# A change to a kernel

A Trainium2 kernel in raw Bass. Each change is traced through the code before it is run; then its result is given, and at the end why.

## The inputs

From the reference program:

~~~python
kernel_name = 'mk_adj_resnorm_d1_adj_r2_b3974e'
_drawn_inputs = setup_inputs
def setup_inputs(seed: int=0):
    np.random.seed(seed)
    _w = jnp.asarray
    def _rec_inputs():
        import jax
        import jax.numpy as jnp
        _gk = jax.random.key(seed)
        x = -0.0002928 + 1 * jax.random.normal(jax.random.fold_in(_gk, 1), (2048, 512), jnp.float32)
        _w = (1.0 + jnp.arange(2048, dtype=jnp.float32)) ** (-0.5)
        _w = _w / _w.mean()
        _pij = jnp.clip(0.00195312 * _w[:, None] * _w[None, :], 0.0, 1.0)
        _a = jax.random.uniform(jax.random.fold_in(_gk, 2), (2048, 2048)) < _pij
        _af = _a.astype(jnp.float32)
        adj = _af
        return (x, adj)
    x, adj = _rec_inputs()
    def _L0_gnn_setup():
        import jax, jax.numpy as jnp
        import numpy as np
        N = 2048
        D_IN = 512
        H = 16
        DH = D_IN // H
        ALPHA = 0.2
        MASK_VAL = -65500.0
        key = jax.random.key(seed)
        ks = jax.random.split(key, 7)
        x = jax.random.normal(ks[0], (N, D_IN), dtype=jnp.float32)
        adj = jax.random.randint(ks[1], (N, N), 0, 2).astype(jnp.float32)
        s = 1.0 / np.sqrt(D_IN)
        W_seq = jax.random.normal(ks[2], (D_IN, D_IN), dtype=jnp.float32) * s
        a1 = jax.random.normal(ks[3], (DH,), dtype=jnp.float32) / np.sqrt(DH)
        a2 = jax.random.normal(ks[4], (DH,), dtype=jnp.float32) / np.sqrt(DH)
        W_out = jax.random.normal(ks[5], (D_IN, D_IN), dtype=jnp.float32) * s
        b_out = jax.random.normal(ks[6], (D_IN,), dtype=jnp.float32) * 0.01
        return {'x': x, 'adj': adj, 'W_seq': W_seq, 'a1': a1, 'a2': a2, 'W_out': W_out, 'b_out': b_out}
    _L0_gnn_all = _L0_gnn_setup()
    _L0_gnn_in = {k: v for k, v in _L0_gnn_all.items() if k in ('W_seq', 'a1', 'a2', 'W_out', 'b_out')}
    del _L0_gnn_all
    return {'x': x, 'adj': adj, 'L0_gnn_W_seq': _L0_gnn_in['W_seq'], 'L0_gnn_a1': _L0_gnn_in['a1'], 'L0_gnn_a2': _L0_gnn_in['a2'], 'L0_gnn_W_out': _L0_gnn_in['W_out'], 'L0_gnn_b_out': _L0_gnn_in['b_out']}
def setup_inputs(seed=0):
    import zlib
    import numpy as np
    out = dict(_drawn_inputs(seed))
    spreads = {}
    factors = {'L0_gnn_b_out': 7.183}
    for name, (base, spread) in spreads.items():
        noise = np.random.default_rng([zlib.crc32(name.encode()), seed]).standard_normal(out[name].shape)
        drawn = base * np.exp(spread * noise) if base else spread * noise
        out[name] = jnp.asarray(drawn.astype(out[name].dtype))
    for name, factor in factors.items():
        out[name] = (out[name] * factor).astype(out[name].dtype)
    return out
~~~

## The kernel

This version passes the check below. Parts that the changes do not touch are left out, as marked.

~~~python
from contextlib import ExitStack
import concourse.bass as bass
from concourse import mybir
F32 = mybir.dt.float32
F16 = mybir.dt.float16
U32 = mybir.dt.uint32
I8 = mybir.dt.int8
F8 = mybir.dt.float8e4
ALU = mybir.AluOpType
ACT = mybir.ActivationFunctionType
AX = mybir.AxisListType
P = 128
N, D, H, DH = 2048, 512, 16, 32
NT = N // P
KT = D // P
SLOPE = 0.2
EPS = 1e-5
HW = DH + 1
VW = 2 * HW
LO = (2.0 ** 11, 1.0)
TOP = 2.0 ** 13
TINY = 2.0 ** -100
EDGE = 56.0
BASE = 64.0
RING = NT
GRP = 4
GROUPS = H // GRP
ITB = 3
BANKS = -(-NT // ITB)
BW = ITB * HW
FULL = NT // ITB * ITB
XS, STAGE = 6, 4
FIVE, SIX, SEVEN = (1, 4, 7, 10, 13), (1, 4, 6, 9, 11, 14), (1, 3, 6, 8, 10, 12, 14)
DVE_TILES = (SIX, SIX, SEVEN, SEVEN, SIX, SIX, SIX, FIVE, SIX, SIX, SIX, FIVE, SIX, SEVEN, SEVEN, SEVEN)
MID, MID_AT = (0,) + (2,) * (H - 1), 7
ROUNDS = (4, 4, 4, 4, 4, 4, 4, 4, 4, 4, 4, 4, 5, 5, 6, 0)
SPLITS = ((1, 2, 3), (4,), (5,), (6,), (7,), (8,), (9,), (10,), (11,), (12,), (13,), (14,), (15,), (), (), ())
SUMS_AT = (None, 1) + (4,) * (H - 2)
VALUES_AT = ((0, 5, 10),) + ((1,),) * (H - 1)
HIGH_AT = ((3, 8, 13),) + ((6,),) * (H - 1)
LOW_AT = ((5, 10, 14),) + ((9,),) * (H - 1)
ADJ_SUMS_AT = 6
FINISH_AT = (11, 12, 13)
LAST = 6
def round_range(h):
    first = sum(ROUNDS[:h])
    return range(first, first + ROUNDS[h])
def dve_count(h, jt):
    return sum(len(DVE_TILES[k]) for k in range(h)) + sum(j in DVE_TILES[h] for j in range(jt + 1))
def act_count(h, jt):
    return NT * h + jt + 1 - dve_count(h, jt)
def gat_kernel(nc, x, adj, W_seq, a1, a2, W_out, b_out, out):
    with ExitStack() as ctx:
        def sb(name, shape, dt):
            return ctx.enter_context(nc.sbuf_tensor(name, shape, dt))
        def sem(name):
            return ctx.enter_context(nc.semaphore(name))
        adj8 = sb("adj8", [P, NT, N], I8)
        Vp = sb("Vp", [P, H, NT, 2, VW], F16)
        acc = sb("acc", [P, NT, H * HW], F32)
        abc = sb("abc", [P, 2, N], F32)
        tring = sb("tring", [P, RING, N], I8)
        low = sb("low", [P, 2, NT * HW], F32)
        cab = sb("cab", [P, GRP, 2, NT * HW], F32)
        ab = sb("ab", [P, NT, 2 * H], F32)
        Es = sb("Es", [P, NT, 2, H], F32)
        xp = sb("xp", [P, NT, 2, HW], F32)
        vsc = sb("vsc", [P, H], F32)
        seq = acc[:].rearrange("p t (h c) -> p t h c", c=HW)
        rows = abc[:].rearrange("p r n -> p (r n)")
        xs = rows[:, 0:XS * D].rearrange("p (r n) -> p r n", r=XS)
        xT = rows[:, XS * D:(XS + 2) * D].rearrange("p (r n) -> p r n", r=2)
        aT = abc[0:H, 1, :]
        half = D // 2
        WC = half + H
        flat = Vp[:].rearrange("p h t s c -> p (h t s c)")
        HV = NT * 2 * VW
        stage = flat[:, 0:2 * STAGE * N].bitcast(F32).rearrange("p (r n) -> p r n", r=STAGE)
        Wx = flat[:, 12 * HV:].bitcast(F32)[:, 0:2 * KT * WC].rearrange("p (k s c) -> p k s c", k=KT, s=2)
# ... lines 80 to 82 left out
        ones, mx, diag, mcol = misc[:, 0:P], misc[:, 128:160], misc[:, 160:192], misc[:, 192:193]
        Mb, vinv = misc[:, 196:196 + 2 * H], misc[:, 228:228 + H]
        idf = misc[:, 372:372 + P]
        E = tring[:, NT - 1, :].bitcast(F32).rearrange("p (t s h) -> p t s h", t=NT, s=2)
# ... lines 87 to 90 left out
        a12 = adj8[:, 0, 0:8 * DH].bitcast(F32)
# ... lines 92 to 94 left out
        def pair(k):
            return free[:, 2 * k * D:2 * (k + 1) * D].rearrange("p (r n) -> p r n", r=2)
        xr, hT, zt, et, yt, ot = (pair(k) for k in range(6))
        HID = 4
# ... lines 99 to 106 left out
        sums = ctx.enter_context(nc.psum_tensor("sums", [P, BANKS, 512], F32))
        bank = [sums[:, k, :] for k in range(BANKS)]
        bank += [ctx.enter_context(nc.psum_tensor(f"bank{k}", [P, 512], F32))[:] for k in range(BANKS, 8)]
        turned_a = (bank[0], bank[1], bank[2], bank[4])
        scratch = nc.dram_tensor("a_rows", [H, N], F32, kind="Internal")
        w_loaded, a12_loaded = [sem(f"w_loaded{k}") for k in range(KT)], sem("a12_loaded")
# ... lines 113 to 116 left out
        x_turned, x_copied, seq_made, ab_copied, seq_copied = (
            sem(s) for s in ("x_turned", "x_copied", "seq_made", "ab_copied", "seq_copied"))
        adj_cast, noedge_set, adj_fixed, adj_turned = (sem(s) for s in ("adj_cast", "noedge_set", "adj_fixed", "adj_turned"))
        adj_ready = [sem("adj_ready0"), sem("adj_ready1")]
        a_turned, a_copied = sem("a_turned"), sem("a_copied")
        a_stored = [sem(f"a_stored{c}") for c in range(4)]
        ones_set, mx_part, mx_ready, mx_turned, mcol_ready, diag_ready, mx_spread, Mb_ready = (
            sem(s) for s in ("ones_set", "mx_part", "mx_ready", "mx_turned", "mcol_ready", "diag_ready", "mx_spread", "Mb_ready"))
        e_in, e_out, r_sum, r_in, r_out = (sem(s) for s in ("e_in", "e_out", "r_sum", "r_in", "r_out"))
        vsc_step, e_scaled = sem("vsc_step"), sem("e_scaled")
        xp_made, high_made, v_ready = sem("xp_made"), sem("high_made"), sem("v_ready")
        abc_loaded = [sem("abc_loaded0"), sem("abc_loaded1")]
        above, u_ready, t_ready, t_free = sem("above"), sem("u_ready"), sem("t_ready"), sem("t_free")
# ... lines 130 to 142 left out
        def x_t(t):
            return x_n[t // 2, t % 2]
        def slot(jt):
            return tring[:, jt, :]
        def slot_free(eng, h, jt):
            if h > 0:
                eng.wait_ge(t_free, NT * (h - 1) + jt + 1)
            else:
                eng.wait_ge(adj_turned, NT)
        def row(h):
            return abc[:, h % 2, :]
        def row_loaded(eng, h):
            eng.wait_ge(abc_loaded[h % 2], 16 * (h // 2 + 1) + (48 if h % 2 == 0 else 0))
        @block.sync
        def _(sp):
            def load_x(t):
                if t >= XS:
                    sp.wait_ge(x_turned, t - XS + 1)
                sp.dma_start(xs[:, t % XS, :], x_t(t)).then_inc(x_loaded[t % XS], 16)
            def load_adj(t):
                if t >= STAGE:
                    sp.wait_ge(adj_cast, t - STAGE + 1)
                sp.dma_start(stage[:, t % STAGE, :], adj_n[t // 2, t % 2]).then_inc(adj_loaded[t % STAGE], 16)
            load_x(0)
            for k in range(KT):
                sp.dma_start(Wx[:, k, :, 0:half], W_seq[k * P:(k + 1) * P, :].rearrange("p (s c) -> p s c", s=2)).then_inc(w_loaded[k], 16)
                if k == 0:
                    sp.dma_start(a12[:, 0:DH], a1.rearrange("(o d) -> o d", o=1).partition_broadcast(P)).then_inc(a12_loaded, 16)
                    sp.dma_start(a12[:, DH:2 * DH], a2.rearrange("(o d) -> o d", o=1).partition_broadcast(P)).then_inc(a12_loaded, 16)
            for t in range(1, XS - 2):
                load_x(t)
            for t in range(NT):
                load_adj(t)
                if t + XS - 2 < NT:
                    load_x(t + XS - 2)
            for c in range(4):
                sp.wait_ge(a_copied, c + 1)
                sp.dma_start(scratch[:, c * 512:(c + 1) * 512], aT[:, c * 512:(c + 1) * 512]).then_inc(a_stored[c], 16)
            sp.wait_ge(x_turned, NT)
            for c in range(4):
                sp.wait_ge(a_stored[c], 16)
                sp.dma_start(row(0)[:, c * 512:(c + 1) * 512],
                             scratch[0:1, c * 512:(c + 1) * 512].partition_broadcast(P)).then_inc(abc_loaded[0], 16)
            for h in range(1, H):
                if h == 1:
                    sp.wait_ge(seq_made, NT)
                if h >= 2:
                    sp.wait_ge(t_ready, NT * (h - 1))
                sp.dma_start(row(h), scratch[h:h + 1, :].partition_broadcast(P)).then_inc(abc_loaded[h % 2], 16)
            sp.wait_ge(t_ready, NT * (H - 1))
            sp.dma_start(Wo_sb, W_out.rearrange("(k p) n -> p k n", p=P)).then_inc(wo_loaded, 16)
            sp.wait_ge(t_free, NT * (H - 2))
            sp.dma_start(bout, b_out.rearrange("(o d) -> o d", o=1).partition_broadcast(P)).then_inc(bout_loaded, 16)
            for i in range(NT + 2):
                r = i % 2
                if i < NT:
                    if i >= 2:
                        sp.wait_ge(y_ready, i - 1)
                    sp.dma_start(xr[:, r, :], x_t(i)).then_inc(xr_loaded[r], 16)
                if i >= 2:
                    sp.wait_ge(out_ready, i - 1)
                    sp.dma_start(out_n[(i - 2) // 2, i % 2], ot[:, r, :]).then_inc(stored[r], 16)
            for q in range(2):
                sp.wait_ge(stored[q], 16 * NT // 2)
        @block.tensor
        def _(pe):
            pe.wait_ge(ident, 2)
            def turn_x(t):
                r = t % 2
                pe.wait_ge(x_loaded[t % XS], 16 * (t // XS + 1))
                if t >= 2:
                    pe.wait_ge(x_copied, t - 1)
                for k in range(KT):
                    mm = pe.transpose(bank[r][:, k * P:(k + 1) * P], xs[:, t % XS, k * P:(k + 1) * P], idf)
                mm.then_inc(x_turned, 1)
            def project(t):
                r = t % 2
                pe.wait_ge(x_copied, t + 1)
                if t >= 2:
                    pe.wait_ge(seq_copied, t - 1)
                for k in range(KT):
                    if t == 0:
                        pe.wait_ge(wa_ready, 2 * k + 2)
                    for s in range(2):
                        mm = pe.matmul(bank[2 + 2 * s + r][:, 0:WC], xT[:, r, k * P:(k + 1) * P], Wx[:, k, s, :],
                                       start=(k == 0), stop=(k == KT - 1))
                mm.then_inc(seq_made, 1)
            def turn_adj(it):
                r = it % 2
                pe.wait_ge(adj_fixed, it + 1)
                if it >= 2:
                    pe.wait_ge(adj_ready[r], it // 2)
                for q in range(NT // 2):
                    mm = pe.transpose(bank[6 + r].bitcast(F16)[:, q * P:(q + 1) * P],
                                      tring[:, it, 2 * q * P:2 * (q + 1) * P].bitcast(F16), idh)
                mm.then_inc(adj_turned, 1)
            def turn_a(tiles):
                for t in tiles:
                    mm = pe.transpose(turned_a[t // 4][0:H, t % 4 * P:(t % 4 + 1) * P], ab[:, t, 0:H], idf)
                    if t % 4 == 3:
                        mm.then_inc(a_turned, 1)
            turn_x(0)
            for t in range(NT - 1):
                turn_x(t + 1)
                project(t)
                turn_adj(t)
            pe.wait_ge(x_copied, NT)
            pe.wait_ge(ab_copied, NT // 2)
            turn_a(range(0, NT // 2))
            project(NT - 1)
            pe.wait_ge(seq_copied, NT - 1)
            turn_a(range(NT // 2, NT - 1))
            turn_adj(NT - 1)
            pe.wait_ge(ab_copied, NT)
            turn_a(range(NT - 1, NT))
            pe.wait_ge(mx_ready, 1)
            pe.wait_ge(a_copied, 1)
            pe.transpose(bank[0][0:2 * H, 0:P], mx, idf).then_inc(mx_turned, 1)
            pe.wait_ge(ones_set, 1)
            pe.wait_ge(diag_ready, 1)
            pe.wait_ge(a_copied, 2)
            pe.matmul(bank[1][:, 0:2 * H], ones[0:2 * H, :], diag[0:2 * H, :], start=True, stop=True).then_inc(mx_spread, 1)
            pe.wait_ge(a_copied, 4)
            pe.wait_ge(seq_copied, NT)
            pe.wait_ge(Mb_ready, 1)
            for s in range(2):
                pe.wait_ge(adj_ready[s], NT // 2)
            def mask_products(h, jt, tiles):
                for it in tiles:
                    b, c = it // ITB, it % ITB
                    mm = pe.matmul(bank[b][:, 0:4 * BW].rearrange("p (v c w) -> p v c w", v=4, c=ITB)[:, :, c, :],
                                   slot(jt)[:, it * P:(it + 1) * P].bitcast(F8), Vp[:, h, jt, :, :],
                                   start=(jt == 0 and c == 0), stop=(jt == NT - 1), skip_group_check=True)
                return mm
            def adj_products(s):
                it, g = s % NT, s // NT
                pe.wait_ge(v_ready, GRP * (g + 1) + 1)
                if s >= 2:
                    pe.wait_ge(adj_copied, s - 1)
                for jt in range(NT):
                    for part in range(2):
                        mm = pe.matmul(bank[6 + s % 2][:, 0:GRP * HW], adj8[:, jt, it * P:(it + 1) * P].bitcast(F8),
                                       Vp[:, GRP * g:GRP * (g + 1), jt, part, HW:VW],
                                       start=(jt == 0 and part == 0), stop=(jt == NT - 1 and part == 1))
                mm.then_inc(adj_done, 1)
            for h in range(H):
                pe.wait_ge(v_ready, h + 2 if h > 0 else 1)
                if h > 0:
                    pe.wait_ge(joined, h)
# ... lines 292 to 313 left out
            for i in range(NT + 1):
                if i < NT:
# ... lines 316 to 318 left out
                    for k in range(KT):
                        mm = pe.transpose(bank[6 + i % 2][:, k * P:(k + 1) * P], hid[:, i % HID, k * P:(k + 1) * P], idl)
                    mm.then_inc(h_turned, 1)
                if i >= 1:
                    q = (i - 1) % 2
# ... lines 324 to 328 left out
                    for k in range(KT):
                        mm = pe.matmul(bank[q], hT[:, q, k * P:(k + 1) * P], Wo_sb[:, k, :],
                                       start=(k == 0), stop=(k == KT - 1))
                    mm.then_inc(z_made, 1)
        @block.scalar
        def _(act):
            def copy_x(t):
                r = t % 2
                act.wait_ge(x_turned, t + 1)
                if t >= 2:
                    act.wait_ge(seq_made, t - 1)
                act.copy(xT[:, r, :], bank[r]).then_inc(x_copied, 1)
            def cast_adj(it):
                r = it % 2
                act.wait_ge(adj_loaded[it % STAGE], 16 * (it // STAGE + 1))
                if it >= 2:
                    act.wait_ge(noedge_set, it - 1)
                act.activation(tring[:, it, :], stage[:, it % STAGE, :], ACT.Copy, bias=BASE, scale=EDGE,
                               accum_out=deg[:, r:r + 1]).then_inc(adj_cast, 1)
            def copy_adj(it):
                act.wait_ge(adj_turned, it + 1)
                turned = bank[7].bitcast(I8).rearrange("p (q i s) -> p q s i", q=NT // 2, s=2)
                act.activation(adj8[:].rearrange("p (q s) n -> p q s n", s=2)[:, :, :, it * P:(it + 1) * P],
                               turned, ACT.Copy, bias=-BASE).then_inc(adj_ready[1], 1)
            copy_x(0)
            for t in range(NT):
                if t + 1 < NT:
                    copy_x(t + 1)
                cast_adj(t)
                if t % 2 == 0 and t > 0:
                    copy_adj(t - 1)
            def copy_a(c):
                act.wait_ge(a_turned, c + 1)
                act.copy(aT[:, c * 512:(c + 1) * 512], turned_a[c][0:H, :]).then_inc(a_copied, 1)
            for c in range(4):
                copy_a(c)
            copy_adj(NT - 1)
            act.wait_ge(e_in, 1)
            act.activation(E[:, :, 1, :], E[:, :, 0, :], ACT.Exp, scale=-SLOPE).then_inc(e_out, 1)
            act.wait_ge(e_out, 1)
            act.activation(E[:, :, 0, :], E[:, :, 0, :], ACT.Exp, scale=-1.0).then_inc(e_out, 1)
            def split_high(k, tiles=slice(0, NT)):
                act.wait_ge(xp_made, k + 2 if k > 0 else tiles.stop // (NT // 2))
                for s in range(2):
                    high = act.activation(Vp[:, k, tiles, 0, s * HW:(s + 1) * HW], xp[:, tiles, s, :], ACT.Copy, scale=1.0 / LO[s])
                high.then_inc(high_made, 1)
            def copy_adj_sums(s):
                it, g = s % NT, s // NT
                act.wait_ge(adj_done, s + 1)
                act.activation(acc[:, it, GRP * HW * g:GRP * HW * (g + 1)], bank[6 + s % 2][:, 0:GRP * HW],
                               ACT.Copy).then_inc(adj_copied, 1)
            def copy_low(tiles):
                if tiles.stop <= FULL:
                    made = sums[:, tiles.start // ITB:tiles.stop // ITB, 2 * BW:4 * BW].rearrange("p b (s w) -> p s b w", s=2)
                    into = low[:, :, HW * tiles.start:HW * tiles.stop].rearrange("p s (b w) -> p s b w", w=BW)
                else:
                    made = bank[BANKS - 1][:, 2 * BW:4 * BW].rearrange("p (s w) -> p s w", s=2)[:, :, 0:HW]
                    into = low[:, :, HW * FULL:HW * NT]
                return act.activation(into, made, ACT.Copy)
            for h in range(H):
                row_loaded(act, h)
                among, behind = ([], []) if h == 0 else (list(round_range(h - 1)[:MID[h - 1]]), list(round_range(h - 1)[MID[h - 1]:]))
                for jt in range(NT):
                    if jt not in DVE_TILES[h]:
                        slot_free(act, h, jt)
                        if h == 0 and jt == NT - 1:
                            act.wait_ge(e_scaled, 2)
                        act.activation(slot(jt), row(h), ACT.Sign, bias=ab[:, jt, H + h:H + h + 1],
                                       scale=-1.0).then_inc(u_ready, 1)
                    if h == 0 and jt == 0:
                        split_high(0, slice(0, NT // 2))
                        split_high(0, slice(NT // 2, NT))
                    if h == 0 and jt == 3:
                        act.wait_ge(r_in, 1)
                        act.activation(ab[:, :, 0:H], ab[:, :, 0:H], ACT.Exp, scale=SLOPE - 1.0).then_inc(r_out, 1)
                    if jt < ADJ_SUMS_AT and among:
                        copy_adj_sums(among.pop(0))
# ... lines 406 to 431 left out
        def _(dve):
# ... lines 433 to 442 left out
            def fix_adj(it):
                r, rows = it % 2, tring[:, it, :].bitcast(U32)
                dve.wait_ge(adj_cast, it + 1)
                dve.tensor_scalar(noedge[:, 4 * r:4 * r + 4], deg[:, r:r + 1].to_broadcast([P, 4]), N * BASE, EDGE,
                                  ALU.is_equal, ALU.mult).then_inc(noedge_set, 1)
                dve.wait_ge(noedge_set, it + 1)
                dve.tensor_tensor(rows, rows, noedge[:, 4 * r:4 * r + 4].bitcast(U32).to_broadcast([P, N // 4]),
                                  ALU.bitwise_or).then_inc(adj_fixed, 1)
            def copy_ab(t):
                r = t % 2
                dve.wait_ge(seq_made, t + 1)
                dve.tensor_copy(ab[:, t, 0:H], bank[2 + r][:, half:WC])
                dve.tensor_scalar(ab[:, t, H:2 * H], bank[4 + r][:, half:WC], -1.0, None, ALU.mult).then_inc(ab_copied, 1)
                for s in range(2):
                    dve.tensor_reduce(nbs[:, t, s * H // 2:(s + 1) * H // 2],
                                      bank[2 + 2 * s + r][:, 0:half].rearrange("p (h d) -> p h d", d=DH), AX.X, ALU.max,
                                      apply_absolute_value=True).then_inc(mx_part, 1)
            def copy_seq(t):
                for s in range(2):
                    copied = dve.tensor_copy(seq[:, t, s * H // 2:(s + 1) * H // 2, 0:DH],
                                             bank[2 + 2 * s + t % 2][:, 0:half].rearrange("p (h d) -> p h d", d=DH))
                copied.then_inc(seq_copied, 1)
            def largest(c):
                dve.wait_ge(ab_copied, 4 * c + 4)
                dve.wait_ge(mx_part, 8 * c + 8 + 2 * c)
                dve.tensor_reduce(mxc[:, c, 0:H], ab[:, 4 * c:4 * c + 4, H:2 * H].rearrange("p t h -> p h t"), AX.X, ALU.min,
                                  negate=True).then_inc(mx_part, 1)
                dve.tensor_reduce(mxc[:, c, H:2 * H], nbs[:, 4 * c:4 * c + 4].rearrange("p t h -> p h t"), AX.X,
                                  ALU.max).then_inc(mx_part, 1)
            def copy_adj(it):
                dve.wait_ge(adj_turned, it + 1)
                turned = bank[6].bitcast(I8).rearrange("p (q i s) -> p q s i", q=NT // 2, s=2)
                dve.tensor_scalar(adj8[:].rearrange("p (q s) n -> p q s n", s=2)[:, :, :, it * P:(it + 1) * P],
                                  turned, -BASE, None, ALU.add).then_inc(adj_ready[0], 1)
            for t in range(NT):
                fix_adj(t)
                if t % 2 == 1:
                    copy_adj(t - 1)
                copy_ab(t)
                if t < NT - 1:
                    copy_seq(t)
                if t % 4 == 3:
                    largest(t // 4)
            dve.wait_ge(mx_part, 10 * (NT // 4))
            dve.tensor_reduce(mx, mxc.rearrange("p c k -> p k c"), AX.X, ALU.max).then_inc(mx_ready, 1)
            copy_seq(NT - 1)
            dve.wait_ge(mx_turned, 1)
            dve.tensor_reduce(mcol[0:2 * H, :], bank[0][0:2 * H, 0:P], AX.X, ALU.max).then_inc(mcol_ready, 1)
            dve.wait_ge(mcol_ready, 1)
            dve.tensor_scalar(diag[0:2 * H, :], idf[0:2 * H, 0:2 * H], mcol[0:2 * H, :], None, ALU.mult).then_inc(diag_ready, 1)
            dve.wait_ge(mx_spread, 1)
            dve.tensor_copy(Mb, bank[1][:, 0:2 * H]).then_inc(Mb_ready, 1)
            dve.wait_ge(Mb_ready, 1)
            Mrow = Mb[:, 0:H].unsqueeze(1).to_broadcast([P, NT, H])
            dve.tensor_tensor(E[:, :, 0, :], ab[:, :, H:2 * H], Mrow, ALU.add).then_inc(e_in, 1)
            dve.tensor_scalar(vsc[:], Mb[:, H:2 * H], TINY, None, ALU.max).then_inc(vsc_step, 1)
            dve.wait_ge(vsc_step, 1)
            dve.tensor_scalar(vsc[:].bitcast(U32), vsc[:].bitcast(U32), 0x7F800000, None, ALU.bitwise_and).then_inc(vsc_step, 1)
            dve.wait_ge(vsc_step, 2)
            dve.reciprocal(vinv, vsc[:]).then_inc(vsc_step, 1)
            dve.wait_ge(vsc_step, 3)
            dve.tensor_scalar(vinv, vinv, TOP, None, ALU.mult).then_inc(vsc_step, 1)
            dve.wait_ge(vsc_step, 4)
            dve.wait_ge(e_out, 2)
            for s in range(2):
                dve.scalar_tensor_tensor(out=Es[:, :, s, :], in0=E[:, :, s, :], scalar=LO[s],
                                         in1=vinv.unsqueeze(1).to_broadcast([P, NT, H]), op0=ALU.mult,
                                         op1=ALU.mult).then_inc(e_scaled, 1)
            dve.wait_ge(seq_copied, NT)
            dve.tensor_copy(seq[:, :, :, DH], vsc[:].unsqueeze(1).to_broadcast([P, NT, H])).then_inc(e_scaled, 1)
            dve.wait_ge(e_scaled, 3)
            def values(k, tiles=slice(0, NT)):
                n = tiles.stop - tiles.start
                dve.tensor_tensor(xp[:, tiles], seq[:, tiles, k, :].unsqueeze(2).to_broadcast([P, n, 2, HW]),
                                  Es[:, tiles, :, k:k + 1].to_broadcast([P, n, 2, HW]), ALU.mult).then_inc(xp_made, 1)
            def split_low(k, tiles=slice(0, NT)):
                dve.wait_ge(high_made, k + 2 if k > 0 else tiles.stop // (NT // 2))
                for s in range(2):
                    low = dve.scalar_tensor_tensor(out=Vp[:, k, tiles, 1, s * HW:(s + 1) * HW],
                                                   in0=Vp[:, k, tiles, 0, s * HW:(s + 1) * HW], scalar=-LO[s],
                                                   in1=xp[:, tiles, s, :], op0=ALU.mult, op1=ALU.add)
                low.then_inc(v_ready, 1)
            def join(h, tiles):
                for s in range(2):
                    if tiles.stop <= FULL:
                        high = sums[:, tiles.start // ITB:tiles.stop // ITB, s * BW:(s + 1) * BW]
                        into, lo = (t[:, HW * tiles.start:HW * tiles.stop].rearrange("p (b w) -> p b w", w=BW)
                                    for t in (cab[:, h % GRP, s], low[:, s]))
                    else:
                        high = bank[BANKS - 1][:, s * BW:s * BW + HW]
                        into, lo = cab[:, h % GRP, s, HW * FULL:], low[:, s, HW * FULL:]
                    both = dve.scalar_tensor_tensor(out=into, in0=lo, scalar=1.0 / LO[s], in1=high, op0=ALU.mult, op1=ALU.add)
                return both
            def finish(step, first, n, done, tiles=slice(0, NT)):
                nt, k = tiles.stop - tiles.start, first % GRP
                part = [cab[:, k:k + n, s, HW * tiles.start:HW * tiles.stop].rearrange("p h (t c) -> p t h c", c=HW) for s in range(2)]
                acc_h, R = seq[:, tiles, first:first + n, :], ab[:, tiles, first:first + n]
                if step == 0:
                    dve.wait_ge(adj_copied, NT * (first // GRP + 1))
                    dve.tensor_tensor(acc_h, acc_h, part[1], ALU.subtract).then_inc(fin_step, 1)
                if step == 1:
                    dve.wait_ge(r_out, 1)
                    dve.wait_ge(fin_step, 3 * done + 1)
                    dve.tensor_tensor(acc_h, acc_h, R.unsqueeze(3).to_broadcast([P, nt, n, HW]), ALU.mult).then_inc(fin_step, 1)
                if step == 2:
                    dve.wait_ge(fin_step, 3 * done + 2)
                    dve.tensor_tensor(acc_h, acc_h, part[0], ALU.add).then_inc(fin_step, 1)
            for q in range(2):
                values(0, slice(q * NT // 2, (q + 1) * NT // 2))
            for h in range(H):
                row_loaded(dve, h)
                def compare(jt):
                    slot_free(dve, h, jt)
                    dve.tensor_scalar(slot(jt), row(h), ab[:, jt, H + h:H + h + 1], -1.0,
                                      ALU.is_gt, ALU.mult).then_inc(above, 1)
# ... lines 558 to 611 left out
            for i in range(NT + 2):
# ... lines 613 to 635 left out
                if i >= 2:
# ... lines 637 to 639 left out
                    dve.tensor_scalar(ot[:, r, :], yt[:, r, :], mv[:, r, 0:1], rstd[:, r:r + 1],
                                      ALU.subtract, ALU.mult).then_inc(out_ready, 1)
        @block.gpsimd
        def _(pool):
            pool.memset(idf, 0.0).then_inc(ident0, 1)
            pool.memset(idh, 0.0).then_inc(ident0, 1)
            pool.wait_ge(ident0, 2)
            for t in (idf, idh):
                pool.affine_select(out=t, in_=t, compare_op=ALU.not_equal, fill=1.0, base=0,
                                   pattern=[[-1, P]], channel_multiplier=1).then_inc(ident, 1)
            pool.wait_ge(a12_loaded, 32)
            for k in range(KT):
                pool.wait_ge(w_loaded[k], 16)
                pool.tensor_tensor(wtmp[1][:, k].rearrange("p (s h) d -> p s h d", s=2),
                                   Wx[:, k, :, 0:half].rearrange("p s (h d) -> p s h d", d=DH),
                                   a12[:, DH:2 * DH].unsqueeze(1).unsqueeze(1).to_broadcast([P, 2, H // 2, DH]), ALU.mult).then_inc(wa_prod[1], 1)
            pool.wait_ge(t_free, NT * (H - 2))
            pool.memset(idl, 0.0).then_inc(ident_l, 1)
            pool.wait_ge(ident_l, 1)
            pool.affine_select(out=idl, in_=idl, compare_op=ALU.not_equal, fill=1.0, base=0,
                               pattern=[[-1, P]], channel_multiplier=1).then_inc(ident_l, 1)
            pool.wait_ge(rden_ready, 1)
            pool.memset(mhalf, -0.5).then_inc(mhalf_set, 1)
            def hidden(i):
                if i >= HID:
                    pool.wait_ge(h_turned, i - HID + 1)
                pool.tensor_tensor(hid[:, i % HID, :].rearrange("p (h d) -> p h d", h=H), seq[:, i, :, 0:DH],
                                   rden[:, i, :].unsqueeze(2).to_broadcast([P, H, DH]), ALU.mult).then_inc(hid_ready, 1)
            def inverse_deviation(i):
                r = i % 2
                pool.wait_ge(mv_ready, i + 1)
                if i >= 2:
                    pool.wait_ge(out_ready, i - 1)
                pool.tensor_scalar(rstd[:, r:r + 1], mv[:, r, 1:2], EPS, None, ALU.add).then_inc(v_eps, 1)
                pool.wait_ge(v_eps, i + 1)
                pool.tensor_tensor(rstd[:, r:r + 1], rstd[:, r:r + 1], mhalf, ALU.pow).then_inc(rstd_ready, 1)
            for i in range(HID):
                if i == ITB:
                    pool.wait_ge(rden_ready, 2)
                hidden(i)
            pool.wait_ge(mhalf_set, 1)
            for i in range(NT):
                if i + HID < NT:
                    hidden(i + HID)
                inverse_deviation(i)
_INS = ["x", "adj", "L0_gnn_W_seq", "L0_gnn_a1", "L0_gnn_a2", "L0_gnn_W_out", "L0_gnn_b_out"]
def kernel(**inputs):
# ... lines 687 to 692 left out
    for name in _INS:
        a = _np.ascontiguousarray(inputs[name])
        arrays[f"in_{name}_dram"] = a
        args.append(nc.dram_tensor(f"in_{name}_dram", a.shape, _mybir.dt.from_np(a.dtype), kind="ExternalInput").ap())
    args.append(nc.dram_tensor("out_0_dram", (N, D), F32, kind="ExternalOutput").ap())
# ... lines 698 to 701 left out
~~~

## The check

Each version is built for the chip and then run in the instruction-level simulator with its race detector on. The run must end, and the outputs must be finite and agree with the reference within bounds. A version can fail by a data race, a semaphore race, a deadlock, NaN or inf, wrong values, a read of memory that it has not written, or a refusal by the build. The simulator fills memory that was never written with NaN and refuses most reads of bytes that still belong to an earlier tile.

## Change 1, to the kernel above

~~~diff
--- before.py
+++ after.py
@@ -27,11 +27,11 @@
 GROUPS = H // GRP
 ITB = 3
 BANKS = -(-NT // ITB)
-BW = ITB * HW
 FULL = NT // ITB * ITB
 XS, STAGE = 6, 4
 FIVE, SIX, SEVEN = (1, 4, 7, 10, 13), (1, 4, 6, 9, 11, 14), (1, 3, 6, 8, 10, 12, 14)
 DVE_TILES = (SIX, SIX, SEVEN, SEVEN, SIX, SIX, SIX, FIVE, SIX, SIX, SIX, FIVE, SIX, SEVEN, SEVEN, SEVEN)
+TURNS = ((), (), (0,), (1,), (2,), (3,), (4, 5), (6, 7)) + tuple((t,) for t in range(8, NT))
 MID, MID_AT = (0,) + (2,) * (H - 1), 7
 ROUNDS = (4, 4, 4, 4, 4, 4, 4, 4, 4, 4, 4, 4, 5, 5, 6, 0)
 SPLITS = ((1, 2, 3), (4,), (5,), (6,), (7,), (8,), (9,), (10,), (11,), (12,), (13,), (14,), (15,), (), (), ())
@@ -60,8 +60,8 @@
         acc = sb("acc", [P, NT, H * HW], F32)
         abc = sb("abc", [P, 2, N], F32)
         tring = sb("tring", [P, RING, N], I8)
-        low = sb("low", [P, 2, NT * HW], F32)
-        cab = sb("cab", [P, GRP, 2, NT * HW], F32)
+        low = sb("low", [P, NT, VW], F32)
+        cab = sb("cab", [P, GRP, NT, VW], F32)
         ab = sb("ab", [P, NT, 2 * H], F32)
         Es = sb("Es", [P, NT, 2, H], F32)
         xp = sb("xp", [P, NT, 2, HW], F32)
@@ -118,12 +118,12 @@
             sem(s) for s in ("x_turned", "x_copied", "seq_made", "ab_copied", "seq_copied"))
         adj_cast, noedge_set, adj_fixed, adj_turned = (sem(s) for s in ("adj_cast", "noedge_set", "adj_fixed", "adj_turned"))
         adj_ready = [sem("adj_ready0"), sem("adj_ready1")]
-        a_turned, a_copied = sem("a_turned"), sem("a_copied")
+        a_turned, a_copied, row0_spread, row0_copied = (sem(s) for s in ("a_turned", "a_copied", "row0_spread", "row0_copied"))
         a_stored = [sem(f"a_stored{c}") for c in range(4)]
         ones_set, mx_part, mx_ready, mx_turned, mcol_ready, diag_ready, mx_spread, Mb_ready = (
             sem(s) for s in ("ones_set", "mx_part", "mx_ready", "mx_turned", "mcol_ready", "diag_ready", "mx_spread", "Mb_ready"))
         e_in, e_out, r_sum, r_in, r_out = (sem(s) for s in ("e_in", "e_out", "r_sum", "r_in", "r_out"))
-        vsc_step, e_scaled = sem("vsc_step"), sem("e_scaled")
+        vsc_step, scales_set, e_scaled = sem("vsc_step"), sem("scales_set"), sem("e_scaled")
         xp_made, high_made, v_ready = sem("xp_made"), sem("high_made"), sem("v_ready")
         abc_loaded = [sem("abc_loaded0"), sem("abc_loaded1")]
         above, u_ready, t_ready, t_free = sem("above"), sem("u_ready"), sem("t_ready"), sem("t_free")
@@ -152,7 +152,10 @@
         def row(h):
             return abc[:, h % 2, :]
         def row_loaded(eng, h):
-            eng.wait_ge(abc_loaded[h % 2], 16 * (h // 2 + 1) + (48 if h % 2 == 0 else 0))
+            if h == 0:
+                eng.wait_ge(row0_copied, 4)
+            else:
+                eng.wait_ge(abc_loaded[h % 2], 16 * ((h + 1) // 2))
         @block.sync
         def _(sp):
             def load_x(t):
@@ -166,9 +169,6 @@
             load_x(0)
             for k in range(KT):
                 sp.dma_start(Wx[:, k, :, 0:half], W_seq[k * P:(k + 1) * P, :].rearrange("p (s c) -> p s c", s=2)).then_inc(w_loaded[k], 16)
-                if k == 0:
-                    sp.dma_start(a12[:, 0:DH], a1.rearrange("(o d) -> o d", o=1).partition_broadcast(P)).then_inc(a12_loaded, 16)
-                    sp.dma_start(a12[:, DH:2 * DH], a2.rearrange("(o d) -> o d", o=1).partition_broadcast(P)).then_inc(a12_loaded, 16)
             for t in range(1, XS - 2):
                 load_x(t)
             for t in range(NT):
@@ -178,11 +178,8 @@
             for c in range(4):
                 sp.wait_ge(a_copied, c + 1)
                 sp.dma_start(scratch[:, c * 512:(c + 1) * 512], aT[:, c * 512:(c + 1) * 512]).then_inc(a_stored[c], 16)
-            sp.wait_ge(x_turned, NT)
             for c in range(4):
                 sp.wait_ge(a_stored[c], 16)
-                sp.dma_start(row(0)[:, c * 512:(c + 1) * 512],
-                             scratch[0:1, c * 512:(c + 1) * 512].partition_broadcast(P)).then_inc(abc_loaded[0], 16)
             for h in range(1, H):
                 if h == 1:
                     sp.wait_ge(seq_made, NT)
@@ -215,18 +212,22 @@
                 for k in range(KT):
                     mm = pe.transpose(bank[r][:, k * P:(k + 1) * P], xs[:, t % XS, k * P:(k + 1) * P], idf)
                 mm.then_inc(x_turned, 1)
-            def project(t):
+            def project(t, columns=slice(0, WC)):
                 r = t % 2
-                pe.wait_ge(x_copied, t + 1)
-                if t >= 2:
-                    pe.wait_ge(seq_copied, t - 1)
+                if columns.start == 0:
+                    pe.wait_ge(x_copied, t + 1)
+                    if t >= 2:
+                        pe.wait_ge(seq_copied, t - 1)
                 for k in range(KT):
-                    if t == 0:
+                    if t == 0 and columns.start == 0:
+                        pe.wait_ge(w_loaded[k], 16)
+                    if t == 0 and columns.start > 0:
                         pe.wait_ge(wa_ready, 2 * k + 2)
                     for s in range(2):
-                        mm = pe.matmul(bank[2 + 2 * s + r][:, 0:WC], xT[:, r, k * P:(k + 1) * P], Wx[:, k, s, :],
-                                       start=(k == 0), stop=(k == KT - 1))
-                mm.then_inc(seq_made, 1)
+                        mm = pe.matmul(bank[2 + 2 * s + r][:, columns], xT[:, r, k * P:(k + 1) * P], Wx[:, k, s, columns],
+                                       start=(k == 0 and columns.start == 0), stop=(k == KT - 1), skip_group_check=(t < 2))
+                if columns.stop == WC:
+                    mm.then_inc(seq_made, 1)
             def turn_adj(it):
                 r = it % 2
                 pe.wait_ge(adj_fixed, it + 1)
@@ -242,10 +243,17 @@
                     if t % 4 == 3:
                         mm.then_inc(a_turned, 1)
             turn_x(0)
-            for t in range(NT - 1):
+            project(0, slice(0, half))
+            turn_x(1)
+            project(1, slice(0, half))
+            turn_x(2)
+            for t in range(2):
+                project(t, slice(half, WC))
+            for t in range(2, NT - 1):
                 turn_x(t + 1)
                 project(t)
-                turn_adj(t)
+                for it in TURNS[t]:
+                    turn_adj(it)
             pe.wait_ge(x_copied, NT)
             pe.wait_ge(ab_copied, NT // 2)
             turn_a(range(0, NT // 2))
@@ -255,14 +263,20 @@
             turn_adj(NT - 1)
             pe.wait_ge(ab_copied, NT)
             turn_a(range(NT - 1, NT))
+            def spread_row0(c):
+                pe.wait_ge(a_copied, c + 1)
+                pe.matmul(turned_a[c], ones[0:1, :], aT[0:1, c * 512:(c + 1) * 512], start=True, stop=True).then_inc(row0_spread, 1)
+            pe.wait_ge(ones_set, 1)
+            spread_row0(0)
             pe.wait_ge(mx_ready, 1)
-            pe.wait_ge(a_copied, 1)
-            pe.transpose(bank[0][0:2 * H, 0:P], mx, idf).then_inc(mx_turned, 1)
-            pe.wait_ge(ones_set, 1)
+            pe.wait_ge(adj_ready[0], NT // 2)
+            pe.transpose(bank[6][0:2 * H, 0:P], mx, idf).then_inc(mx_turned, 1)
+            spread_row0(1)
             pe.wait_ge(diag_ready, 1)
-            pe.wait_ge(a_copied, 2)
-            pe.matmul(bank[1][:, 0:2 * H], ones[0:2 * H, :], diag[0:2 * H, :], start=True, stop=True).then_inc(mx_spread, 1)
-            pe.wait_ge(a_copied, 4)
+            pe.matmul(bank[6][:, 0:2 * H], ones[0:2 * H, :], diag[0:2 * H, :], start=True, stop=True).then_inc(mx_spread, 1)
+            spread_row0(2)
+            spread_row0(3)
+            pe.wait_ge(row0_copied, 4)
             pe.wait_ge(seq_copied, NT)
             pe.wait_ge(Mb_ready, 1)
             for s in range(2):
@@ -270,7 +284,7 @@
             def mask_products(h, jt, tiles):
                 for it in tiles:
                     b, c = it // ITB, it % ITB
-                    mm = pe.matmul(bank[b][:, 0:4 * BW].rearrange("p (v c w) -> p v c w", v=4, c=ITB)[:, :, c, :],
+                    mm = pe.matmul(bank[b][:, c * 2 * VW:(c + 1) * 2 * VW],
                                    slot(jt)[:, it * P:(it + 1) * P].bitcast(F8), Vp[:, h, jt, :, :],
                                    start=(jt == 0 and c == 0), stop=(jt == NT - 1), skip_group_check=True)
                 return mm
@@ -332,6 +346,8 @@
                     mm.then_inc(z_made, 1)
         @block.scalar
         def _(act):
+            act.dma_start(a12[:, 0:DH], a1.rearrange("(o d) -> o d", o=1).partition_broadcast(P)).then_inc(a12_loaded, 16)
+            act.dma_start(a12[:, DH:2 * DH], a2.rearrange("(o d) -> o d", o=1).partition_broadcast(P)).then_inc(a12_loaded, 16)
             def copy_x(t):
                 r = t % 2
                 act.wait_ge(x_turned, t + 1)
@@ -355,18 +371,27 @@
                 if t + 1 < NT:
                     copy_x(t + 1)
                 cast_adj(t)
-                if t % 2 == 0 and t > 0:
-                    copy_adj(t - 1)
+                if t > 0:
+                    for it in TURNS[t - 1]:
+                        if it % 2 == 1:
+                            copy_adj(it)
             def copy_a(c):
                 act.wait_ge(a_turned, c + 1)
                 act.copy(aT[:, c * 512:(c + 1) * 512], turned_a[c][0:H, :]).then_inc(a_copied, 1)
             for c in range(4):
                 copy_a(c)
+            def copy_row0(c):
+                act.wait_ge(row0_spread, c + 1)
+                act.copy(row(0)[:, c * 512:(c + 1) * 512], turned_a[c]).then_inc(row0_copied, 1)
             copy_adj(NT - 1)
+            copy_row0(0)
+            copy_row0(1)
             act.wait_ge(e_in, 1)
             act.activation(E[:, :, 1, :], E[:, :, 0, :], ACT.Exp, scale=-SLOPE).then_inc(e_out, 1)
             act.wait_ge(e_out, 1)
             act.activation(E[:, :, 0, :], E[:, :, 0, :], ACT.Exp, scale=-1.0).then_inc(e_out, 1)
+            copy_row0(2)
+            copy_row0(3)
             def split_high(k, tiles=slice(0, NT)):
                 act.wait_ge(xp_made, k + 2 if k > 0 else tiles.stop // (NT // 2))
                 for s in range(2):
@@ -377,14 +402,17 @@
                 act.wait_ge(adj_done, s + 1)
                 act.activation(acc[:, it, GRP * HW * g:GRP * HW * (g + 1)], bank[6 + s % 2][:, 0:GRP * HW],
                                ACT.Copy).then_inc(adj_copied, 1)
+            def by_bank(tiles):
+                return sums[:, tiles.start // ITB:tiles.stop // ITB, 0:ITB * 2 * VW].rearrange("p b (c w) -> p b c w", c=ITB)
             def copy_low(tiles):
-                if tiles.stop <= FULL:
-                    made = sums[:, tiles.start // ITB:tiles.stop // ITB, 2 * BW:4 * BW].rearrange("p b (s w) -> p s b w", s=2)
-                    into = low[:, :, HW * tiles.start:HW * tiles.stop].rearrange("p s (b w) -> p s b w", w=BW)
-                else:
-                    made = bank[BANKS - 1][:, 2 * BW:4 * BW].rearrange("p (s w) -> p s w", s=2)[:, :, 0:HW]
-                    into = low[:, :, HW * FULL:HW * NT]
-                return act.activation(into, made, ACT.Copy)
+                for s in range(2):
+                    if tiles.stop <= FULL:
+                        into = low[:, tiles, s * HW:(s + 1) * HW].rearrange("p (b c) w -> p b c w", c=ITB)
+                        made = by_bank(tiles)[:, :, :, VW + s * HW:VW + (s + 1) * HW]
+                    else:
+                        into, made = low[:, FULL, s * HW:(s + 1) * HW], bank[BANKS - 1][:, VW + s * HW:VW + (s + 1) * HW]
+                    copied = act.activation(into, made, ACT.Copy, scale=1.0 / LO[s])
+                return copied
             for h in range(H):
                 row_loaded(act, h)
                 among, behind = ([], []) if h == 0 else (list(round_range(h - 1)[:MID[h - 1]]), list(round_range(h - 1)[MID[h - 1]:]))
@@ -476,8 +504,10 @@
                                   turned, -BASE, None, ALU.add).then_inc(adj_ready[0], 1)
             for t in range(NT):
                 fix_adj(t)
-                if t % 2 == 1:
-                    copy_adj(t - 1)
+                if t > 0:
+                    for it in TURNS[t - 1]:
+                        if it % 2 == 0:
+                            copy_adj(it)
                 copy_ab(t)
                 if t < NT - 1:
                     copy_seq(t)
@@ -487,11 +517,11 @@
             dve.tensor_reduce(mx, mxc.rearrange("p c k -> p k c"), AX.X, ALU.max).then_inc(mx_ready, 1)
             copy_seq(NT - 1)
             dve.wait_ge(mx_turned, 1)
-            dve.tensor_reduce(mcol[0:2 * H, :], bank[0][0:2 * H, 0:P], AX.X, ALU.max).then_inc(mcol_ready, 1)
+            dve.tensor_reduce(mcol[0:2 * H, :], bank[6][0:2 * H, 0:P], AX.X, ALU.max).then_inc(mcol_ready, 1)
             dve.wait_ge(mcol_ready, 1)
             dve.tensor_scalar(diag[0:2 * H, :], idf[0:2 * H, 0:2 * H], mcol[0:2 * H, :], None, ALU.mult).then_inc(diag_ready, 1)
             dve.wait_ge(mx_spread, 1)
-            dve.tensor_copy(Mb, bank[1][:, 0:2 * H]).then_inc(Mb_ready, 1)
+            dve.tensor_copy(Mb, bank[6][:, 0:2 * H]).then_inc(Mb_ready, 1)
             dve.wait_ge(Mb_ready, 1)
             Mrow = Mb[:, 0:H].unsqueeze(1).to_broadcast([P, NT, H])
             dve.tensor_tensor(E[:, :, 0, :], ab[:, :, H:2 * H], Mrow, ALU.add).then_inc(e_in, 1)
@@ -508,9 +538,9 @@
                 dve.scalar_tensor_tensor(out=Es[:, :, s, :], in0=E[:, :, s, :], scalar=LO[s],
                                          in1=vinv.unsqueeze(1).to_broadcast([P, NT, H]), op0=ALU.mult,
                                          op1=ALU.mult).then_inc(e_scaled, 1)
+            dve.wait_ge(e_scaled, 2)
+            dve.wait_ge(scales_set, 1)
             dve.wait_ge(seq_copied, NT)
-            dve.tensor_copy(seq[:, :, :, DH], vsc[:].unsqueeze(1).to_broadcast([P, NT, H])).then_inc(e_scaled, 1)
-            dve.wait_ge(e_scaled, 3)
             def values(k, tiles=slice(0, NT)):
                 n = tiles.stop - tiles.start
                 dve.tensor_tensor(xp[:, tiles], seq[:, tiles, k, :].unsqueeze(2).to_broadcast([P, n, 2, HW]),
@@ -523,19 +553,16 @@
                                                    in1=xp[:, tiles, s, :], op0=ALU.mult, op1=ALU.add)
                 low.then_inc(v_ready, 1)
             def join(h, tiles):
-                for s in range(2):
-                    if tiles.stop <= FULL:
-                        high = sums[:, tiles.start // ITB:tiles.stop // ITB, s * BW:(s + 1) * BW]
-                        into, lo = (t[:, HW * tiles.start:HW * tiles.stop].rearrange("p (b w) -> p b w", w=BW)
-                                    for t in (cab[:, h % GRP, s], low[:, s]))
-                    else:
-                        high = bank[BANKS - 1][:, s * BW:s * BW + HW]
-                        into, lo = cab[:, h % GRP, s, HW * FULL:], low[:, s, HW * FULL:]
-                    both = dve.scalar_tensor_tensor(out=into, in0=lo, scalar=1.0 / LO[s], in1=high, op0=ALU.mult, op1=ALU.add)
-                return both
+                into, lo = cab[:, h % GRP, tiles, :], low[:, tiles, :]
+                if tiles.stop <= FULL:
+                    high = sums[:, tiles.start // ITB:tiles.stop // ITB, 0:ITB * 2 * VW].rearrange("p b (c w) -> p b c w", c=ITB)[:, :, :, 0:VW]
+                    into, lo = (t.rearrange("p (b c) w -> p b c w", c=ITB) for t in (into, lo))
+                else:
+                    high, into, lo = bank[BANKS - 1][:, 0:VW], cab[:, h % GRP, FULL, :], low[:, FULL, :]
+                return dve.tensor_tensor(into, lo, high, ALU.add)
             def finish(step, first, n, done, tiles=slice(0, NT)):
                 nt, k = tiles.stop - tiles.start, first % GRP
-                part = [cab[:, k:k + n, s, HW * tiles.start:HW * tiles.stop].rearrange("p h (t c) -> p t h c", c=HW) for s in range(2)]
+                part = [cab[:, k:k + n, tiles, s * HW:(s + 1) * HW].rearrange("p h t c -> p t h c") for s in range(2)]
                 acc_h, R = seq[:, tiles, first:first + n, :], ab[:, tiles, first:first + n]
                 if step == 0:
                     dve.wait_ge(adj_copied, NT * (first // GRP + 1))
@@ -653,6 +680,9 @@
                 pool.tensor_tensor(wtmp[1][:, k].rearrange("p (s h) d -> p s h d", s=2),
                                    Wx[:, k, :, 0:half].rearrange("p s (h d) -> p s h d", d=DH),
                                    a12[:, DH:2 * DH].unsqueeze(1).unsqueeze(1).to_broadcast([P, 2, H // 2, DH]), ALU.mult).then_inc(wa_prod[1], 1)
+            pool.wait_ge(vsc_step, 2)
+            pool.wait_ge(seq_copied, NT)
+            pool.tensor_copy(seq[:, :, :, DH], vsc[:].unsqueeze(1).to_broadcast([P, NT, H])).then_inc(scales_set, 1)
             pool.wait_ge(t_free, NT * (H - 2))
             pool.memset(idl, 0.0).then_inc(ident_l, 1)
             pool.wait_ge(ident_l, 1)
~~~

### Trace

1. The diff, in order.
 - `BW` goes and `TURNS` arrives (which transposes of adj follow which projection).
 - `low` and `cab` become `[.., NT, VW]`.
 - New semaphores are `row0_spread`, `row0_copied` and `scales_set`.
 - `row_loaded` gets a new rule for row 0 and new counts.
 - The sync queue loses the a12 loads, the `x_turned` wait and the four row-0 loads.
 - `project` is split by columns for t = 0, 1 (banks 2 to 5), and the PE loop uses `TURNS`.
 - `spread_row0` matmuls go into `turned_a` (banks 0, 1, 2, 4), and the maximum's transpose and spread move to bank 6.
 - `mask_products` lays its output out contiguously per tile.
 - ACT issues the a12 loads, runs `copy_row0`, and gets new `copy_low` views and scale.
 - DVE gets `TURNS` copies, bank 6 reads, and new `join` and `finish`. Pool writes `seq[..., DH]`.

2. Split projection. `project(0, slice(0, half))` waits x_copied 1 and w_loaded[k] 16, and writes columns 0:256 of banks 2 and 4 with `start` at k = 0. `project(1, ..)` does the same in banks 3 and 5. Do columns 256:272 begin clean when the second part runs with `start` false? The Trainium skill's PSUM page says a first_mm matmul clears the bits over the whole 2 KiB bank and that a later matmul overwrites where the bit is clear. So k = 0 overwrites and k = 1 to 3 accumulate. The second part for t = 0 waits wa_ready 2, 4, 6, 8. `seq_made` rises only with `columns.stop == WC`, so `copy_x(2)`, which waits seq_made 1, cannot overwrite xT[0] before the second part has read it. This closes.

3. Does the start deadlock? `turn_x(2)` waits x_copied 1 and x_loaded[2], and x tiles 1 to 3 are loaded unconditionally. `copy_x(1)` waits only x_turned 2. wa_ready needs a12_loaded 32, which is now raised by two DMAs at the head of the ACT queue with no wait in front. Both increments are needed for 32, so the wait cannot be met early. The DVE part of wa is left out; its semaphores are not renamed.

4. `TURNS` by hand; it has 8 + 8 = 16 entries.
 - PE t = 2 turns 0, t = 3 turns 1, t = 6 turns 4 and 5, t = 7 turns 6 and 7, t = 14 turns 14. 15 is turned explicitly.
 - `turn_adj(5)` waits adj_ready[1] 2, from copies 1 and 3. ACT does copy 1 at t = 4 and copy 3 at t = 6, behind `copy_x(7)`, whose `turn_x(7)` precedes on PE.
 - `turn_adj(6)` waits adj_ready[0] 3, and copy 4 is on DVE at t = 7 ahead of `copy_ab(7)`. `fix_adj(7)` needs adj_cast 8; the ACT `copy_x(8)` ahead of it needs `turn_x(8)`, which opens PE t = 7.
 - `turn_adj(14)` waits adj_ready[0] 7, and copy 12 runs at DVE t = 13.

 No cycle appears. a12 lies in adj8 row 0, columns 0 to 255, which copies 0 and 1 overwrite. They follow `turn_adj(0)`, which PE runs after wa_ready 8, so a12 has been used by then.

5. Row 0, write side. `copy_row0(c)` writes abc[:, 0, 512c : 512c + 512], the bytes of xs slots 0 to 3. The removed `sp.wait_ge(x_turned, NT)` guarded those. Now ACT waits row0_spread c + 1, raised by a matmul issued after every `turn_x`; the tensor engine page states that matmuls start and complete in program order. The write side is safe. Banks 0, 1, 2, 4: each spread waits a_copied c + 1, so ACT has read the old contents first.

6. Row 0, read side. `spread_row0(c)` reads `aT[0:1, c * 512:(c + 1) * 512]`, and `aT = abc[0:H, 1, :]`. That is partition 0 of abc row 1. Who writes abc row 1 next? The sync queue does, at h = 1: `sp.dma_start(row(h), scratch[h:h + 1, :]...)`, with row(1) = abc[:, 1, :], all 128 partitions and all 2048 columns. What does sync wait for first? a_copied 1 to 4 (for the scratch stores), a_stored[0..3] 16, then seq_made 16.

7. Do any of those waits imply that the spreads have read? a_copied is raised by ACT's `copy_a`, and each spread itself comes after a_copied. a_stored follows the scratch DMAs alone. seq_made 16 is raised by `project(15)`, which PE issues before `turn_a(range(NT // 2, NT - 1))` and so before every spread. No sync wait names row0_spread, row0_copied, mx_spread or Mb_ready. Its next t_ready wait comes at h = 2, after the row(1) DMA.

8. How far apart are the two sides? PE after a_copied 4 still has `spread_row0(1)` behind mx_ready and adj_ready[0] 8, and `spread_row0(2)` and `(3)` behind diag_ready, a DVE chain of transpose, reduce and scale. Sync needs only about one DMA round trip after a_copied 4. The read of aT columns 1024 to 2047 and the write of row(1) therefore have no edge between them in either direction. In the passing code the scratch DMAs were the printed readers of aT at this stage, and a_stored covered them; the added matmul readers carry no wait to sync. If the DMA lands first, row 0 receives head 1's values.

9. Remaining row counts. `row_loaded` gives h = 1: 16, h = 2: 16, h = 3: 32, h = 14: 16 * 7 = 112. abc_loaded[0] now gets one DMA per even h from 2, so seven by h = 14. These agree.

10. Bank 6 for the maximum. The mx transpose waits adj_ready[0] 8, so DVE has finished its last read of bank 6 (copy 14). The spread waits diag_ready, after mcol was reduced from bank 6. Mb is copied before Mb_ready, which PE awaits before later products. ACT waits e_in between `copy_row0(1)` and `copy_row0(2)`, and e_in depends on mx_spread, which PE issues after spread 1 only. No cycle.

11. Mask layout. VW = 66, three tiles of 132 give 396 of 512 columns, one bank. Part 0 (high) is at 0:66 and part 1 (low) at 66:132, matching `copy_low` at VW + s * HW and `join` at 0:VW. The scale 1/LO[s] moves from `join` into `copy_low`. `join` takes one PSUM input and one SBUF input, within the VectorE limit. `low` and `cab` keep their sizes: 2 * 16 * 33 = 16 * 66.

12. Pool's `seq[..., DH]` waits vsc_step 2, after the mask step on vsc, and seq_copied 16. DVE waits scales_set 1 before `values`. Operands are all in SBUF. This is ordered.

13. Weighing. One fault stands: the PE reads of abc[0, 1, :] in `spread_row0` and the sync DMA into row(1) share bytes with no semaphore chain between them. It is unordered on every schedule, so the race detector should meet it before any value is compared. Wrong finite values would be the consequence behind it. The forecast is a data race.

Verdict before the run: it fails with a data race (chance of passing: 4 in 100).

### Result

The version failed with a data race.

~~~text
RaceCondition: Single-core race (core 0)
WRITE(abc) without proper synchronization with prior op READ(abc) which is PE instruction #353, but this WRITE is only synchronized with PE instructions through #352. The current op is SDMA packets on HWDGE queue of SP (qSPDynamicHW) engines 0,1,2,3,4,5,6,7,8,9,10,11,12,13,14,15 (#40 on engine 0).
Prior Instruction I-679 :  PE Matmult wait:S[a_copied]>=1 out=[dt.float32@sums_set:[[3072, 128], [1, 512]]] in=[dt.float32@abc_set+2048:[[4096, 1], [1, 512]], dt.float32@Vp_set+15168:[[16896, 1], [1, 128]]] start_tensor_calc=True stop_tensor_calc=True tile_size=(32, 128) tile_position=(0, 0)  update:S[row0_spread]++1
Current Instruction I-123 :  SP DMACopy wait:S[seq_made]>=16 out=[dt.float32@abc_set+2048:[[4096, 128], [1, 2048]]] in=[dt.float32@a_rows_set+2048:[[0, 128], [1, 2048]]] queue=qSPDynamicHW mode=Copy oob_is_err=True cce_op=AluOpType.bypass single_packet=False ant_dge_precooked=True  update:S[abc_loaded1]+=16
~~~

## Trying a fix

Steps 6 to 8 found it. Prior I-679, PE #353, is `spread_row0(0)` reading `abc_set+2048`, partition 0 of abc row 1; current I-123 is the h = 1 DMA into row(1). Its sync chain reaches PE #352 only. The DMA needs all four spreads complete: `row0_spread` 4.

~~~diff
--- before.py
+++ after.py
@@ -183,5 +183,5 @@
             for h in range(1, H):
                 if h == 1:
-                    sp.wait_ge(seq_made, NT)
+                    sp.wait_ge(row0_spread, 4)
                 if h >= 2:
                     sp.wait_ge(t_ready, NT * (h - 1))
~~~

The fourth `row0_spread` increment follows all four aT reads and, in PE order, `project(15)`, so the old `seq_made` order is kept. The `a_stored` waits still cover the scratch reads. No deadlock is expected: the spreads need ACT and DVE work whose sync loads were issued earlier, and head 0 does not use row(1). What remains is a second fault hidden by the first, perhaps in left-out lines. Chance of passing: 85 in 100.

The patched version passed the check.

The run confirms that one wait replacing another removes the reported race and shows no second fault in the simulator; the patched version was not run on a chip. The patch cures the fault: `row0_spread` 4 also stands for `seq_made` 16 in PE order, so dropping that wait loses nothing. It gives up only the overlap of the row(1) load with the spreads and the `diag_ready` chain they wait for.

## Why change 1 failed

The rule is the message's: a write must be synchronized with the earlier read of the same bytes. In the passing kernel no spread read `aT`; the scratch stores read it there, and a_stored covered them.

A chip is exposed too: nothing in the failing code holds the DMA back until the spreads have read. A DMA that lands first would put head 1's values into row 0.

The trace in hindsight. The forecast of a data race was right, for the real cause. Steps 6 and 7 decided it: they list sync's waits and find that none covers the spreads.

Step 8 has one slip: "a DVE chain of transpose, reduce and scale". The transpose is `pe.transpose(bank[6][0:2 * H, 0:P], mx, idf)` on PE; DVE does the reduce and the scale.

Step 8 picks columns 1024 to 2047 as the exposed part; the reported pair is the first spread, columns 0 to 511, equally without an edge.

Recounts hold: TURNS 16 entries, 396 of 512 columns, 112 for h = 14, 1056 values per partition in `low`.

Step 3 left the DVE part of wa open, its lines being unprinted. The patched version, with one wait replaced, passes the check, so the simulator shows no fault there or in the parts that steps 4 and 9 to 12 judge.

To carry over. When a change adds a reader of a buffer, as here where a matmul takes the place of a DMA round trip, find the next writer of those bytes and check that something orders that write after the new reader, not only after the old ones.
